# A change to a kernel

A Trainium2 kernel in raw Bass. Each change is traced through the code before it is run; then its result is given, and at the end why.

## The inputs

From the reference program:

~~~python
kernel_name = 'mk_xattn_seq_d1_seqx_r2_07db13'
_drawn_inputs = setup_inputs
def setup_inputs(seed: int=0):
    np.random.seed(seed)
    _w = jnp.asarray
    def _rec_inputs():
        import jax
        import jax.numpy as jnp
        _rk = jax.random.key(seed)
        x = -7.109e-05 + 0.9999 * jax.random.normal(jax.random.fold_in(_rk, 1), (8, 224, 512), jnp.float32)
        _lenS = 224 - jax.random.randint(jax.random.fold_in(_rk, 7), (8,), 0, max(1, 224 // 4) + 1, jnp.int32)
        _lenS2 = 750 - jax.random.randint(jax.random.fold_in(_rk, 8), (8,), 0, max(1, 750 // 4) + 1, jnp.int32)
        _ctx_1024P = jax.random.normal(jax.random.fold_in(_rk, 11), (8, 16, 512), jnp.float32)
        _ctx_1024c = jax.random.dirichlet(jax.random.fold_in(_rk, 511), 0.3 * jnp.ones((16,), jnp.float32), (8, 750))
        _ctx_1024t = jnp.einsum('bsk,bkd->bsd', _ctx_1024c, _ctx_1024P)
        _ctx_1024t = _ctx_1024t * jax.lax.rsqrt(jnp.mean(jnp.square(_ctx_1024t)) + 1e-12) * 0.953939
        ctx_1024 = -5.72187e-05 + 0.999849 * (_ctx_1024t + 0.3 * jax.random.normal(jax.random.fold_in(_rk, 611), (8, 750, 512), jnp.float32))
        return (x, ctx_1024)
    x, ctx_1024 = _rec_inputs()
    def _L0_xattn_setup():
        import jax, jax.numpy as jnp
        import numpy as np
        TOPK = 10
        NUM_HEADS = 16
        key = jax.random.key(seed)
        ks = jax.random.split(key, 8)
        B, N, S, D = (32, 1024, 1024, 512)
        sc = 1.0 / np.sqrt(D)
        return {'base_hidden': jax.random.normal(ks[0], (B, N, D), jnp.float32), 'scaffold_hidden': jax.random.normal(ks[1], (B, S, D), jnp.float32), 'in_proj_w': jax.random.normal(ks[2], (3 * D, D), jnp.float32) * sc, 'in_proj_b': jax.random.normal(ks[3], (3 * D,), jnp.float32) * 0.02, 'out_w': jax.random.normal(ks[4], (D, D), jnp.float32) * sc, 'out_b': jax.random.normal(ks[5], (D,), jnp.float32) * 0.02, 'score_w': jax.random.normal(ks[6], (1, D), jnp.float32) * sc, 'score_b': jax.random.normal(ks[7], (1,), jnp.float32) * 0.02}
    _L0_xattn_all = _L0_xattn_setup()
    _L0_xattn_in = {k: v for k, v in _L0_xattn_all.items() if k in ('in_proj_w', 'in_proj_b', 'out_w', 'out_b', 'score_w', 'score_b')}
    del _L0_xattn_all
    return {'x': x, 'ctx_1024': ctx_1024, 'L0_xattn_in_proj_w': _L0_xattn_in['in_proj_w'], 'L0_xattn_in_proj_b': _L0_xattn_in['in_proj_b'], 'L0_xattn_out_w': _L0_xattn_in['out_w'], 'L0_xattn_out_b': _L0_xattn_in['out_b'], 'L0_xattn_score_w': _L0_xattn_in['score_w'], 'L0_xattn_score_b': _L0_xattn_in['score_b']}
def setup_inputs(seed=0):
    import zlib
    import numpy as np
    out = dict(_drawn_inputs(seed))
    spreads = {}
    factors = {'L0_xattn_in_proj_b': 8.0, 'L0_xattn_out_b': 8.0}
    for name, (base, spread) in spreads.items():
        noise = np.random.default_rng([zlib.crc32(name.encode()), seed]).standard_normal(out[name].shape)
        drawn = base * np.exp(spread * noise) if base else spread * noise
        out[name] = jnp.asarray(drawn.astype(out[name].dtype))
    for name, factor in factors.items():
        out[name] = (out[name] * factor).astype(out[name].dtype)
    return out
~~~

## The kernel

This version passes the check below. Lines that stand in the diff are not repeated here, as marked.

~~~python
from contextlib import ExitStack
import concourse.bass as bass
from concourse import mybir
F32 = mybir.dt.float32
I32 = mybir.dt.int32
U32 = mybir.dt.uint32
# ... lines 7 to 13 stand in the diff
P = 128
DT = D // P
HPT = P // DH
S_T = 6
S_P = S // S_T
BANK_T = S_T // 2
X_P = N // 2
HQ = HEADS * TOPK
GROUPS = [(0, 2), (2, B)]
GB = max(b1 - b0 for b0, b1 in GROUPS)
# ... lines 24 to 30 stand in the diff
def build(nc, x, ctx_rows, ctx_cols, wq, wk, wv, wo, in_bias, out_b, score_w, score_b, out):
    x_rows = x.rearrange("b n d -> (b n) d")
    out_rows = out.rearrange("b n d -> (b n) d")
    x_pairs = x.rearrange("b (p j) d -> p b j d", j=2)
    out_pairs = out.rearrange("b (p j) d -> p b j d", j=2)
    stack = ExitStack()
    with stack:
        def sb(name, shape, dt=F32):
            return stack.enter_context(nc.sbuf_tensor(name, shape, dt))
        def ps(name, shape):
            return stack.enter_context(nc.psum_tensor(name, shape, F32))
        def sem(name):
            return stack.enter_context(nc.semaphore(name))
        x_sb = sb("x_sb", [X_P, B, 2, D])
        wq_sb = sb("wq_sb", [P, DT, D])
        wk_sb = sb("wk_sb", [P, DT, D])
        wv_sb = sb("wv_sb", [P, DT, D])
        wo_sb = sb("wo_sb", [P, DT, D])
        bias_sb = sb("bias_sb", [P, 3, DT])
        out_b_sb = sb("out_b_sb", [BQ, D])
        score_w_sb = sb("score_w_sb", [X_P, D])
        score_b_sb = sb("score_b_sb", [GB, 1])
        ctx_c = [sb(f"ctx_c{n}", [P, DT, S_T, S_P]) for n in range(2)]
        ctx_r = [sb(f"ctx_r{n}", [S_P, S_T, D]) for n in range(2)]
        ident = sb("ident", [P, P])
        ones = sb("ones", [P, P])
        own_batch = sb("own_batch", [GB, GB, TOPK])
        row_base_i = sb("row_base_i", [GB, len(GROUPS)], I32)
        row_base = sb("row_base", [GB, len(GROUPS)])
        products = [sb(f"product{j}", [X_P, D]) for j in range(2)]
        scores = sb("scores", [X_P, 2, B])
        score_rows = sb("score_rows", [GB, N])
        score_rest = sb("score_rest", [GB, N])
        top = sb("top", [GB, 16])
        top_idx = sb("top_idx", [GB, 16], U32)
        idx_diag = sb("idx_diag", [GB, len(GROUPS), BQ])
# ... lines 67 to 78 stand in the diff
        inv_sum = sb("inv_sum", [P, HQ])
        mix = sb("mix", [P, DT, HEADS, BQ])
        o_T = sb("o_T", [P, DT, BQ])
        y_sb = sb("y_sb", [BQ, D])
        logits_ps = [ps(f"logits_ps{n}", [P, 2, 512]) for n in range(2)]
# ... lines 84 to 90 stand in the diff
        ctx_c_in = [sem(f"ctx_c_in{n}") for n in range(2)]
        ctx_r_in = [sem(f"ctx_r_in{n}") for n in range(2)]
        consts_cleared, consts_done, vec_consts = sem("consts_cleared"), sem("consts_done"), sem("vec_consts")
        scored, scores_T, topk_step = sem("scored"), sem("scores_T"), sem("topk_step")
        idx_diag_done, idx_moved, idx_ready = sem("idx_diag_done"), sem("idx_moved"), sem("idx_ready")
        gathered = [sem(f"gathered{g}") for g in range(len(GROUPS))]
# ... lines 97 to 109 stand in the diff
            def load_cols(b, n):
                sp.dma_start(ctx_c[n][:, :, :, :], ctx_cols[b, :, :, :, :]).then_inc(ctx_c_in[n], 16)
            def load_rows(b, n):
                sp.dma_start(ctx_r[n][0:CTX_MAIN, :, :], ctx_rows[b, 0:CTX_MAIN, :, :]).then_inc(ctx_r_in[n], 16)
                sp.dma_start(ctx_r[n][CTX_MAIN:S_P, :, :], ctx_rows[b, CTX_MAIN:S_P, :, :]).then_inc(ctx_r_in[n], 16)
            def load_x(b0, b1):
                for b in range(b0, b1):
                    sp.dma_start(x_sb[:, b, :, :], x_pairs[:, b, :, :]).then_inc(x_in[b], 16)
            def copy_x(b):
                sp.dma_start(out_pairs[:, b, :, :], x_sb[:, b, :, :]).then_inc(x_copied, 16)
            load_x(*GROUPS[0])
            sp.dma_start(wq_sb[:, :, :], wq).then_inc(wq_in, 16)
            sp.dma_start(wk_sb[:, :, :], wk).then_inc(wk_in, 16)
            load_x(GROUPS[1][0], GROUPS[1][0] + 2)
            sp.wait_ge(gathered[0], 16)
            load_cols(0, 0)
            load_cols(1, 1)
            load_x(GROUPS[1][0] + 2, B)
            load_rows(0, 0)
# ... lines 129 to 142 stand in the diff
            sp.dma_start(wo_sb[:, :, :], wo).then_inc(wo_in, 16)
            sp.wait_ge(scattered, 16)
        @block.gpsimd
        def _(pool):
            pool.memset(ident[:, :], 0.0).then_inc(consts_cleared, 1)
            pool.memset(own_batch[:, :, :], 0.0).then_inc(consts_cleared, 1)
            pool.memset(idx_diag[:, :, :], 0.0).then_inc(consts_done, 1)
            pool.wait_ge(consts_cleared, 2)
            pool.affine_select(out=ident[:, :], in_=ident[:, :], compare_op=ALU.not_equal, fill=1.0,
                               base=0, pattern=[[-1, P]], channel_multiplier=1).then_inc(consts_done, 1)
            pool.affine_select(out=own_batch[:, :, :], in_=own_batch[:, :, :], compare_op=ALU.not_equal, fill=1.0,
                               base=0, pattern=[[-1, GB], [0, TOPK]], channel_multiplier=1).then_inc(consts_done, 1)
            pool.iota(row_base_i[:, :], pattern=[[GROUPS[1][0] * N, len(GROUPS)]], base=0, channel_multiplier=N)\
                .then_inc(consts_done, 1)
            def gather(g):
                pool.wait_ge(idx_ready, g + 1)
                pool.indirect_dma_start(out=picked[g][:, :], out_offset=None, in_=x_rows,
# ... lines 160 to 177 stand in the diff
                                    in_=y_sb[:, :], in_offset=None).then_inc(scattered, 16)
        @block.scalar
        def _(act):
            act.dma_start(score_w_sb[:, :], score_w.broadcast_to([X_P, D])).then_inc(score_w_in, 16)
            act.dma_start(score_b_sb[:, :], score_b.broadcast_to([GB, 1])).then_inc(score_b_in, 16)
# ... lines 183 to 209 stand in the diff
                dve.wait_ge(x_in[b], 16)
                for j in range(2):
                    if b:
                        dve.wait_ge(scored, 2 * b + j - 1)
                    nc.vector.tensor_tensor_reduce(
                        out=products[j][:, :], in0=x_sb[:, b, j, :], in1=score_w_sb[:, :], scale=1.0, scalar=0.0,
                        op0=ALU.mult, op1=ALU.add, accum_out=scores[:, j, b:b + 1]).then_inc(scored, 1)
            def link(ins, step):
                ins.then_inc(topk_step, 1)
                dve.wait_ge(topk_step, step)
            def choose_eight(g):
                nb = GROUPS[g][1] - GROUPS[g][0]
# ... lines 222 to 228 stand in the diff
                nc.vector.match_replace(score_rest[0:nb, :], top[0:nb, 0:8], score_rows[0:nb, :], LOWEST)\
                    .then_inc(topk_step, 1)
            def choose_rest(g):
                b0, b1 = GROUPS[g]
                nb = b1 - b0
                dve.wait_ge(topk_step, 6 * g + 4)
                link(nc.vector.max(top[0:nb, 8:16], score_rest[0:nb, :]), 6 * g + 5)
                link(nc.vector.max_index(top_idx[0:nb, 8:16], top[0:nb, 8:16], score_rest[0:nb, :]), 6 * g + 6)
                nc.vector.scalar_tensor_tensor(
                    out=idx_diag[0:nb, g, b0 * TOPK:b1 * TOPK].rearrange("p (b q) -> p b q", q=TOPK),
                    in0=top_idx[0:nb, 0:TOPK].unsqueeze(1).broadcast_to([nb, nb, TOPK]),
                    scalar=row_base[0:nb, g:g + 1], in1=own_batch[0:nb, 0:nb, :], op0=ALU.add, op1=ALU.mult)\
# ... lines 241 to 300 stand in the diff
                    nc.vector.tensor_tensor(o_T[:, e, :], heads_ps[e][:, 0:BQ],
                                            bias_sb[:, 2, e:e + 1].broadcast_to([P, BQ]), ALU.add).then_inc(o_done, 1)
            def finish_output():
                dve.wait_ge(out_b_in, 16)
                for half in range(2):
                    cols = slice(half * (D // 2), (half + 1) * (D // 2))
                    dve.wait_ge(y_ps, half + 1)
                    nc.vector.tensor_tensor(y_sb[:, cols], logits_ps[0][0:BQ, half, 0:D // 2], out_b_sb[:, cols],
                                            ALU.add).then_inc(y_done, 1)
            for g in range(len(GROUPS)):
                nc.vector.memset(q_diag[g][:, :, :, :, :], 0.0).then_inc(vec_consts, 1)
            nc.vector.memset(ones[:, :], 1.0).then_inc(vec_consts, 1)
            dve.wait_ge(consts_done, 4)
            nc.vector.tensor_copy(row_base[:, :], row_base_i[:, :]).then_inc(vec_consts, 1)
            dve.wait_ge(vec_consts, 4)
            dve.wait_ge(score_w_in, 16)
            score(0)
            score(1)
            dve.wait_ge(score_b_in, 16)
            choose_eight(0)
# ... lines 321 to 358 stand in the diff
            finish_heads()
            finish_output()
        @block.tensor
        def _(pe):
            def keep_warm(n):
                for _ in range(n):
                    nc.tensor.matmul(logits_ps[1][:, 1, 0:P], ones[:, :], ones[:, :], start=True, stop=True)
# ... lines 366 to 460 stand in the diff
                    for e in range(DT):
                        for t in range(2 * half, 2 * half + 2):
                            for h in range(HPT):
                                c = e * P + h * DH
                                last = nc.tensor.matmul(heads_ps[e][h * DH:(h + 1) * DH, 0:BQ], wv_sb[:, t, c:c + DH],
                                                        mix[:, t, e * HPT + h, :],
                                                        start=(t == 0), stop=(t == DT - 1), skip_group_check=True)
                        if half:
                            last.then_inc(o_ps, 1)
            def project_output():
                for half in range(2):
                    cols = slice(half * (D // 2), (half + 1) * (D // 2))
                    for e in range(DT):
                        if half == 0:
                            pe.wait_ge(o_done, e + 1)
                        last = nc.tensor.matmul(logits_ps[0][0:BQ, half, 0:D // 2], o_T[:, e, :], wo_sb[:, e, cols],
                                                start=(e == 0), stop=(e == DT - 1))
                    last.then_inc(y_ps, 1)
            pe.wait_ge(consts_done, 4)
            pe.wait_ge(vec_consts, 3)
            keep_warm(WARM_SCORES)
            transpose_scores(0)
            keep_warm(WARM_CHOICE)
            move_idx(0)
            keep_warm(WARM_GATHER)
            transpose_picked(0)
            keep_warm(2)
# ... lines 488 to 514 stand in the diff
def kernel(x, ctx_1024, L0_xattn_in_proj_w, L0_xattn_in_proj_b, L0_xattn_out_w, L0_xattn_out_b,
           L0_xattn_score_w, L0_xattn_score_b):
    import numpy as np
    import concourse.bacc as bacc
    from concourse.bass_utils import run_bass_kernel_spmd
    ctx = np.asarray(ctx_1024)
    in_w = np.asarray(L0_xattn_in_proj_w)
    def in_major(w):
        return w.reshape(D, DT, P).transpose(2, 1, 0)
    arrays = {
        "x": np.asarray(x),
        "ctx_rows": ctx.reshape(B, S_P, S_T, D),
        "ctx_cols": ctx.reshape(B, S_P, S_T, DT, P).transpose(0, 4, 3, 2, 1),
        "wq": in_major(in_w[0:D]),
        "wk": in_w[D:2 * D].reshape(DT, P, D).transpose(1, 0, 2),
        "wv": in_major(in_w[2 * D:3 * D]),
        "wo": in_major(np.asarray(L0_xattn_out_w)),
        "in_bias": np.asarray(L0_xattn_in_proj_b).reshape(3, DT, P).transpose(2, 0, 1),
        "out_b": np.asarray(L0_xattn_out_b).reshape(1, D),
        "score_w": np.asarray(L0_xattn_score_w).reshape(1, D),
        "score_b": np.asarray(L0_xattn_score_b).reshape(1, 1),
    }
    nc = bacc.Bacc("TRN2", target_bir_lowering=False, num_devices=1)
    feeds, args = {}, []
    for name, a in arrays.items():
        a = np.ascontiguousarray(a)
        feeds[name + "_dram"] = a
        args.append(nc.dram_tensor(name + "_dram", a.shape, mybir.dt.from_np(a.dtype), kind="ExternalInput").ap())
    out = nc.dram_tensor("out_dram", (B, N, D), F32, kind="ExternalOutput").ap()
    build(nc, *args, out)
    return run_bass_kernel_spmd(nc, [feeds], core_ids=[0]).results[0]["out_dram"]
~~~

## The check

Each version is built for the chip and then run in the instruction-level simulator with its race detector on. The run must end, and the outputs must be finite and agree with the reference within bounds. A version can fail by a data race, a semaphore race, a deadlock, NaN or inf, wrong values, a read of memory that it has not written, or a refusal by the build. The simulator fills memory that was never written with NaN and refuses most reads of bytes that still belong to an earlier tile.

## Change 1, to the kernel above

~~~diff
--- before.py
+++ after.py
@@ -7,7 +7,6 @@
 ALU = mybir.AluOpType
 ACT = mybir.ActivationFunctionType
 AX = mybir.AxisListType
-RMAX = bass.bass_isa.ReduceOp.max
 B, N, D, S = 8, 224, 512, 750
 HEADS, TOPK = 16, 10
 DH = D // HEADS
@@ -24,7 +23,8 @@
 BQ = B * TOPK
 SCALE = float(DH) ** -0.5
 LOWEST = -3.4028234663852886e38
-QK_STEPS = DT + 1
+QK_STEPS = DT
+HC = HPT * TOPK
 QK_UNITS = 2 * QK_STEPS
 WARM_SCORES, WARM_CHOICE, WARM_GATHER = 11, 14, 18
 CTX_MAIN = 120
@@ -67,12 +67,15 @@
         row_idx = [sb(f"row_idx{g}", [b1 * TOPK, 1], U32) for g, (b0, b1) in enumerate(GROUPS)]
         picked = [sb(f"picked{g}", [b1 * TOPK, D]) for g, (b0, b1) in enumerate(GROUPS)]
         picked_T = [sb(f"picked_T{g}", [P, DT, b1 * TOPK]) for g, (b0, b1) in enumerate(GROUPS)]
-        key_bias = sb("key_bias", [P, DT, P])
         q_diag = [sb(f"q_diag{g}", [P, DT, b1 - b0, HPT, TOPK])
                   for g, (b0, b1) in enumerate(GROUPS)]
         qk = sb("qk", [P, B, QK_STEPS, HQ])
         col_max = sb("col_max", [S_P, HQ])
-        all_max = sb("all_max", [S_P, HQ])
+        key_dot = sb("key_dot", [HC, B, DT])
+        head_max = sb("head_max", [HC, DT])
+        biased_max = sb("biased_max", [HC, DT])
+        head_shift = sb("head_shift", [HC, DT])
+        shift_diag = sb("shift_diag", [HC, DT, HC])
         shift = sb("shift", [S_P, HQ])
         probs = [sb(f"probs{n}", [S_P, S_T, HQ]) for n in range(2)]
         prob_sum = [sb(f"prob_sum{n}", [S_P, HQ]) for n in range(2)]
@@ -84,7 +87,9 @@
         mix_ps = [ps(f"mix_ps{n}", [P, 512]) for n in range(2)]
         misc_ps = [ps(f"misc_ps{n}", [P, 512]) for n in range(2)]
         heads_ps = [misc_ps[1][:, :], misc_ps[0][:, :], logits_ps[1][:, 0, :], logits_ps[1][:, 1, :]]
-        fold_ps = mix_ps + misc_ps
+        fold_ps = [mix_ps + misc_ps, [logits_ps[1][:, 0, :], logits_ps[1][:, 1, :]] + mix_ps]
+        max_T_ps = misc_ps[1]
+        shift_ps = misc_ps[0]
         x_in = [sem(f"x_in{b}") for b in range(B)]
         score_w_in, score_b_in, bias_in, out_b_in = sem("score_w_in"), sem("score_b_in"), sem("bias_in"), sem("out_b_in")
         wq_in, wk_in, wv_in, wo_in = sem("wq_in"), sem("wk_in"), sem("wv_in"), sem("wo_in")
@@ -97,13 +102,23 @@
         picked_T_ps, picked_T_done = sem("picked_T_ps"), sem("picked_T_done")
         q_ps, q_done = sem("q_ps"), sem("q_done")
         qk_ps, qk_done = sem("qk_ps"), sem("qk_done")
-        logits_done, max_done, max_step, shift_done = sem("logits_done"), sem("max_done"), sem("max_step"), sem("shift_done")
+        logits_done, max_done, max_T_done = sem("logits_done"), sem("max_done"), sem("max_T_done")
+        key_dot_ps, key_dot_done = sem("key_dot_ps"), sem("key_dot_done")
+        head_step, diag_done, shift_sum, shift_done = sem("head_step"), sem("diag_done"), sem("shift_sum"), sem("shift_done")
         shifted, exp_done, sum_done, den_done = sem("shifted"), sem("exp_done"), sem("sum_done"), sem("den_done")
         inv_done = sem("inv_done")
         mix_ready = [sem(f"mix_ready{n}") for n in range(2)]
         mix_out = [sem(f"mix_out{n}") for n in range(2)]
         o_ps, o_done, y_ps, y_done = sem("o_ps"), sem("o_done"), sem("y_ps"), sem("y_done")
         x_copied, scattered = sem("x_copied"), sem("scattered")
+        def scores_from(g):
+            return misc_ps[1][0:GROUPS[0][1], 0:N] if g == 0 else mix_ps[1][0:GROUPS[1][1] - GROUPS[1][0], 0:N]
+        def idx_from(g):
+            return misc_ps[1][0:GROUPS[0][1] * TOPK, N:N + 1] if g == 0 else logits_ps[0][0:BQ, 1, 0:1]
+        def key_dot_from(g):
+            nb = GROUPS[g][1] - GROUPS[g][0]
+            bank = logits_ps[1][:, 0, :] if g == 0 else misc_ps[1]
+            return bank[0:HC, 0:nb * DT].rearrange("p (b e) -> p b e", e=DT)
         block = stack.enter_context(nc.Block())
         @block.sync
         def _(sp):
@@ -129,14 +144,12 @@
             load_rows(1, 1)
             for b in range(B):
                 sp.wait_ge(x_in[b], 16)
-            with sp.Fori(0, B // 2 - 1) as i:
-                for n in range(2):
-                    b = i * 2 + (2 + n)
-                    sp.wait_ge(logits_done, i * 2 + (1 + n))
-                    load_cols(b, n)
-                    sp.wait_ge(mix_ready[1], i * 2 + (1 + n))
-                    load_rows(b, n)
-                    copy_x(i * 2 + n)
+            for b in range(2, B):
+                sp.wait_ge(logits_done, b - 1)
+                load_cols(b, b % 2)
+                sp.wait_ge(mix_ready[1], b - 1)
+                load_rows(b, b % 2)
+                copy_x(b - 2)
             copy_x(B - 2)
             copy_x(B - 1)
             sp.dma_start(wv_sb[:, :, :], wv).then_inc(wv_in, 16)
@@ -160,18 +173,7 @@
                                         in_offset=bass.IndirectOffsetOnAxis(ap=row_idx[g][:, 0:1], axis=0))\
                     .then_inc(gathered[g], 16)
             gather(0)
-            for b in range(B):
-                if b in (GROUPS[0][0], GROUPS[1][0]):
-                    pool.wait_ge(qk_done, QK_UNITS if b < GROUPS[1][0] else 2 * QK_UNITS)
-                pool.wait_ge(max_done, b + 1)
-                pool.wait_ge(shifted, b)
-                pool.tensor_tensor(col_max[:, :], col_max[:, :], qk[0:S_P, b, DT, :], ALU.add).then_inc(max_step, 1)
-                pool.wait_ge(max_step, b * 2 + 1)
-                pool.partition_all_reduce(all_max[:, :], col_max[:, :], S_P, RMAX).then_inc(max_step, 1)
-                pool.wait_ge(max_step, b * 2 + 2)
-                pool.tensor_tensor(shift[:, :], qk[0:S_P, b, DT, :], all_max[:, :], ALU.subtract).then_inc(shift_done, 1)
-                if b == 1:
-                    gather(1)
+            gather(1)
             pool.wait_ge(x_copied, 16 * B)
             pool.wait_ge(y_done, 2)
             pool.indirect_dma_start(out=out_rows, out_offset=bass.IndirectOffsetOnAxis(ap=row_idx[1][:, 0:1], axis=0),
@@ -183,27 +185,34 @@
             act.dma_start(bias_sb[:, :, :], in_bias).then_inc(bias_in, 16)
             def copy_queries(g):
                 b0, b1 = GROUPS[g]
+                picked_ps = misc_ps[1] if g == 0 else logits_ps[0][:, 0, :]
                 act.wait_ge(picked_T_ps, g + 1)
-                nc.scalar.activation(picked_T[g][:, :, :], misc_ps[1][:, 0:DT * b1 * TOPK]
+                nc.scalar.activation(picked_T[g][:, :, :], picked_ps[:, 0:DT * b1 * TOPK]
                                      .rearrange("p (t q) -> p t q", t=DT), ACT.Copy).then_inc(picked_T_done, 1)
                 for u in range(QK_UNITS):
                     half, step = u // QK_STEPS, u % QK_STEPS
                     act.wait_ge(qk_ps, g * QK_UNITS + u + 1)
                     nc.scalar.activation(
                         qk[:, b0:b1, step, half * (HQ // 2):(half + 1) * (HQ // 2)].rearrange("p b (e c) -> p e b c", e=2),
-                        fold_ps[u % 4][:, 0:HQ // 2 * (b1 - b0)].rearrange("p (e b c) -> p e b c", e=2, b=b1 - b0),
+                        fold_ps[g][u % 4][:, 0:HQ // 2 * (b1 - b0)].rearrange("p (e b c) -> p e b c", e=2, b=b1 - b0),
                         ACT.Copy).then_inc(qk_done, 1)
+            def copy_shift(b):
+                act.wait_ge(shift_sum, b + 1)
+                if b:
+                    act.wait_ge(shifted, 2 * b)
+                nc.scalar.activation(shift[:, :], shift_ps[0:S_P, HQ:2 * HQ], ACT.Copy).then_inc(shift_done, 1)
             def exponential(b, n):
-                act.wait_ge(shifted, b + 1)
-                nc.scalar.activation(probs[n][:, :, :], probs[n][:, :, :], ACT.Exp, scale=SCALE).then_inc(exp_done, 1)
+                for k in range(2):
+                    act.wait_ge(shifted, 2 * b + k + 1)
+                    part = probs[n][:, k * BANK_T:(k + 1) * BANK_T, :]
+                    nc.scalar.activation(part, part, ACT.Exp, scale=SCALE).then_inc(exp_done, 1)
             copy_queries(0)
             act.dma_start(out_b_sb[:, :], out_b.broadcast_to([BQ, D])).then_inc(out_b_in, 16)
-            exponential(0, 0)
-            exponential(1, 1)
-            copy_queries(1)
-            with act.Fori(1, B // 2) as i:
-                exponential(i * 2, 0)
-                exponential(i * 2 + 1, 1)
+            for b in range(B):
+                copy_shift(b)
+                exponential(b, b % 2)
+                if b == 1:
+                    copy_queries(1)
         @block.vector
         def _(dve):
             def score(b):
@@ -222,7 +231,7 @@
                 dve.wait_ge(scores_T, g + 1)
                 link(nc.vector.tensor_scalar(
                     score_rows[0:nb, :].rearrange("b (p j) -> b j p", j=2),
-                    misc_ps[1][0:nb, 0:N].rearrange("b (j p) -> b j p", j=2), score_b_sb[0:nb, 0:1], None, ALU.add),
+                    scores_from(g).rearrange("b (j p) -> b j p", j=2), score_b_sb[0:nb, 0:1], None, ALU.add),
                     6 * g + 1)
                 link(nc.vector.max(top[0:nb, 0:8], score_rows[0:nb, :]), 6 * g + 2)
                 nc.vector.max_index(top_idx[0:nb, 0:8], top[0:nb, 0:8], score_rows[0:nb, :]).then_inc(topk_step, 1)
@@ -241,60 +250,76 @@
                     .then_inc(idx_diag_done, 1)
             def move_idx(g):
                 dve.wait_ge(idx_moved, g + 1)
-                nc.vector.tensor_copy(row_idx[g][:, :], misc_ps[1][0:GROUPS[g][1] * TOPK, N:N + 1]).then_inc(idx_ready, 1)
+                nc.vector.tensor_copy(row_idx[g][:, :], idx_from(g)).then_inc(idx_ready, 1)
             def spread_queries(g):
                 b0, b1 = GROUPS[g]
                 nb = b1 - b0
                 for half in range(2):
+                    q_from = misc_ps[half] if g == 0 else logits_ps[0][:, 1 - half, :]
                     dve.wait_ge(q_ps, 2 * g + half + 1)
                     for h in range(HPT):
                         rows = slice(h * DH, (h + 1) * DH)
                         last = nc.vector.tensor_tensor(
                             q_diag[g][rows, 2 * half:2 * half + 2, :, h, :],
-                            misc_ps[half][rows, 0:2 * nb * TOPK].rearrange("p (t b q) -> p t b q", t=2, b=nb),
+                            q_from[rows, 0:2 * nb * TOPK].rearrange("p (t b q) -> p t b q", t=2, b=nb),
                             bias_sb[rows, 0, 2 * half:2 * half + 2].unsqueeze(2).unsqueeze(3)
                             .broadcast_to([DH, 2, nb, TOPK]), ALU.add)
                     last.then_inc(q_done, 1)
+            def copy_key_dot(g):
+                b0, b1 = GROUPS[g]
+                dve.wait_ge(key_dot_ps, g + 1)
+                nc.vector.tensor_copy(key_dot[:, b0:b1, :], key_dot_from(g)).then_inc(key_dot_done, 1)
             def tiles(n):
                 return logits_ps[n][0:S_P, :, 0:BANK_T * HQ].rearrange("p k (t c) -> p k t c", t=BANK_T)
             def find_max(b, n):
                 dve.wait_ge(logits_done, b + 1)
+                if b:
+                    dve.wait_ge(max_T_done, b)
                 nc.vector.tensor_reduce(col_max[:, :], tiles(n).rearrange("p k t c -> p c k t"), AX.XY, ALU.max)\
                     .then_inc(max_done, 1)
-            def subtract_max(b, n, waits_mix):
+            def find_shift(b):
+                dve.wait_ge(max_T_done, b + 1)
+                nc.vector.tensor_reduce(head_max[:, :], max_T_ps[0:HC, 0:DT * S_P].rearrange("p (e s) -> p e s", e=DT),
+                                        AX.X, ALU.max).then_inc(head_step, 1)
+                dve.wait_ge(key_dot_done, 1 if b < GROUPS[0][1] else 2)
+                dve.wait_ge(head_step, 3 * b + 1)
+                nc.vector.tensor_tensor(biased_max[:, :], head_max[:, :], key_dot[:, b, :], ALU.add).then_inc(head_step, 1)
+                dve.wait_ge(head_step, 3 * b + 2)
+                nc.vector.tensor_tensor(head_shift[:, :], key_dot[:, b, :], biased_max[:, :], ALU.subtract)\
+                    .then_inc(head_step, 1)
+                dve.wait_ge(head_step, 3 * b + 3)
+                if b:
+                    dve.wait_ge(shift_sum, b)
+                nc.vector.tensor_tensor(
+                    shift_diag[:, :, :], ident[0:HC, 0:HC].unsqueeze(1).broadcast_to([HC, DT, HC]),
+                    head_shift[:, :].unsqueeze(2).broadcast_to([HC, DT, HC]), ALU.mult).then_inc(diag_done, 1)
+            def subtract_max(b, n):
                 dve.wait_ge(shift_done, b + 1)
-                if waits_mix:
+                if b >= 2:
                     dve.wait_ge(mix_ready[1], b - 1)
-                nc.vector.tensor_tensor(
-                    probs[n][:, :, :].rearrange("p (k t) c -> p k t c", k=2), tiles(n),
-                    shift[:, :].unsqueeze(1).unsqueeze(2).broadcast_to([S_P, 2, BANK_T, HQ]), ALU.add)\
-                    .then_inc(shifted, 1)
-            def sum_probs(b, n, waits_den):
-                dve.wait_ge(exp_done, b + 1)
-                if waits_den:
+                for k in range(2):
+                    nc.vector.tensor_tensor(
+                        probs[n][:, k * BANK_T:(k + 1) * BANK_T, :], tiles(n)[:, k, :, :],
+                        shift[:, :].unsqueeze(1).broadcast_to([S_P, BANK_T, HQ]), ALU.add).then_inc(shifted, 1)
+            def sum_probs(b, n):
+                dve.wait_ge(exp_done, 2 * b + 2)
+                if b >= 2:
                     dve.wait_ge(den_done, b - 1)
                 nc.vector.tensor_reduce(prob_sum[n][:, :], probs[n][:, :, :].rearrange("p t c -> p c t"), AX.X, ALU.add)\
                     .then_inc(sum_done, 1)
             def invert(b):
                 dve.wait_ge(den_done, b + 1)
-                if not isinstance(b, int) or b:
+                if b:
                     dve.wait_ge(mix_out[1], b)
                 nc.vector.reciprocal(inv_sum[:, :], misc_ps[0][:, 0:HQ]).then_inc(inv_done, 1)
             def normalise(b, half):
                 dve.wait_ge(inv_done, b + 1)
                 dve.wait_ge(mix_ready[half], b + 1)
                 nc.vector.tensor_tensor(
-                    mix[:, 2 * half:2 * half + 2, :, bass.ds(b * TOPK, TOPK)],
+                    mix[:, 2 * half:2 * half + 2, :, b * TOPK:(b + 1) * TOPK],
                     mix_ps[half][:, 0:2 * HQ].rearrange("p (t h q) -> p t h q", t=2, h=HEADS),
                     inv_sum[:, :].rearrange("p (h q) -> p h q", h=HEADS).unsqueeze(1).broadcast_to([P, 2, HEADS, TOPK]),
                     ALU.mult).then_inc(mix_out[half], 1)
-            def batch(b, n, waits=True):
-                find_max(b, n)
-                subtract_max(b, n, waits)
-                invert(b - 1)
-                normalise(b - 1, 0)
-                normalise(b - 1, 1)
-                sum_probs(b, n, waits)
             def finish_heads():
                 for e in range(DT):
                     dve.wait_ge(o_ps, e + 1)
@@ -321,38 +346,43 @@
             choose_rest(0)
             move_idx(0)
             dve.wait_ge(bias_in, 16)
-            nc.vector.tensor_copy(key_bias[:, :, :], bias_sb[:, 1, :].unsqueeze(2).broadcast_to([P, DT, P]))\
-                .then_inc(vec_consts, 1)
             spread_queries(0)
-            score(2)
-            score(3)
-            score(4)
-            score(5)
+            copy_key_dot(0)
+            for b in range(GROUPS[1][0], B - 2):
+                score(b)
             find_max(0, 0)
-            score(6)
-            score(7)
-            subtract_max(0, 0, False)
+            find_shift(0)
+            score(B - 2)
+            score(B - 1)
+            subtract_max(0, 0)
             choose_eight(1)
             find_max(1, 1)
+            find_shift(1)
             choose_rest(1)
-            sum_probs(0, 0, False)
+            sum_probs(0, 0)
+            subtract_max(1, 1)
             move_idx(1)
-            subtract_max(1, 1, False)
             invert(0)
             normalise(0, 0)
-            sum_probs(1, 1, False)
             normalise(0, 1)
+            sum_probs(1, 1)
             invert(1)
             normalise(1, 0)
             normalise(1, 1)
             spread_queries(1)
+            copy_key_dot(1)
             find_max(2, 0)
-            subtract_max(2, 0, True)
-            sum_probs(2, 0, True)
-            with dve.Fori(1, B // 2 - 1) as i:
-                batch(i * 2 + 1, 1)
-                batch(i * 2 + 2, 0)
-            batch(B - 1, 1)
+            find_shift(2)
+            subtract_max(2, 0)
+            for b in range(3, B):
+                sum_probs(b - 1, (b - 1) % 2)
+                find_max(b, b % 2)
+                find_shift(b)
+                subtract_max(b, b % 2)
+                invert(b - 1)
+                normalise(b - 1, 0)
+                normalise(b - 1, 1)
+            sum_probs(B - 1, (B - 1) % 2)
             invert(B - 1)
             normalise(B - 1, 0)
             normalise(B - 1, 1)
@@ -366,95 +396,127 @@
             def transpose_scores(g):
                 b0, b1 = GROUPS[g]
                 pe.wait_ge(scored, 2 * b1)
-                if g:
-                    pe.wait_ge(qk_done, QK_UNITS)
                 for j in range(2):
-                    last = nc.tensor.transpose(misc_ps[1][0:b1 - b0, j * X_P:(j + 1) * X_P],
+                    last = nc.tensor.transpose(scores_from(g)[:, j * X_P:(j + 1) * X_P],
                                                scores[:, j, b0:b1], ident[0:X_P, 0:X_P])
                 last.then_inc(scores_T, 1)
             def move_idx(g):
                 pe.wait_ge(idx_diag_done, g + 1)
+                if g:
+                    pe.wait_ge(shifted, 2)
                 for k in range(g + 1):
                     b0, b1 = GROUPS[k]
-                    last = nc.tensor.matmul(misc_ps[1][0:GROUPS[g][1] * TOPK, N:N + 1],
-                                            idx_diag[0:b1 - b0, k, 0:GROUPS[g][1] * TOPK], ones[0:b1 - b0, 0:1],
-                                            start=(k == 0), stop=(k == g))
+                    last = nc.tensor.matmul(idx_from(g), idx_diag[0:b1 - b0, k, 0:GROUPS[g][1] * TOPK],
+                                            ones[0:b1 - b0, 0:1], start=(k == 0), stop=(k == g))
                 last.then_inc(idx_moved, 1)
             def transpose_picked(g):
                 nq = GROUPS[g][1] * TOPK
+                picked_ps = misc_ps[1] if g == 0 else logits_ps[0][:, 0, :]
                 pe.wait_ge(gathered[g], 16)
-                if g:
-                    pe.wait_ge(qk_done, g * QK_UNITS)
                 for t in range(DT):
-                    last = nc.tensor.transpose(misc_ps[1][:, t * nq:(t + 1) * nq], picked[g][:, t * P:(t + 1) * P],
+                    last = nc.tensor.transpose(picked_ps[:, t * nq:(t + 1) * nq], picked[g][:, t * P:(t + 1) * P],
                                                ident[0:nq, 0:nq])
                 last.then_inc(picked_T_ps, 1)
             def project_queries(g):
                 b0, b1 = GROUPS[g]
                 nq = (b1 - b0) * TOPK
+                if g:
+                    pe.wait_ge(idx_ready, 2)
                 pe.wait_ge(picked_T_done, g + 1)
-                if g:
-                    pe.wait_ge(inv_done, 2)
                 for half in range(2):
+                    q_to = misc_ps[half] if g == 0 else logits_ps[0][:, 1 - half, :]
                     for k in range(2):
                         e = 2 * half + k
                         for t in range(DT):
-                            last = nc.tensor.matmul(misc_ps[half][:, k * nq:(k + 1) * nq], wq_sb[:, t, e * P:(e + 1) * P],
+                            last = nc.tensor.matmul(q_to[:, k * nq:(k + 1) * nq], wq_sb[:, t, e * P:(e + 1) * P],
                                                     picked_T[g][:, t, b0 * TOPK:b1 * TOPK], start=(t == 0), stop=(t == DT - 1))
                     last.then_inc(q_ps, 1)
             def fold_keys(g):
                 w = HPT * TOPK * (GROUPS[g][1] - GROUPS[g][0])
                 pe.wait_ge(q_done, 2 * g + 1)
+                if g:
+                    pe.wait_ge(shifted, 2 * GROUPS[0][1])
                 for u in range(QK_UNITS):
                     half, step = u // QK_STEPS, u % QK_STEPS
                     if u >= 4:
                         pe.wait_ge(qk_done, g * QK_UNITS + u - 3)
-                    elif u < 2 and g:
-                        pe.wait_ge(mix_out[u], GROUPS[0][1])
-                    if u == 3:
+                    elif u >= 2 and g:
+                        pe.wait_ge(mix_out[u - 2], GROUPS[0][1])
+                    if half == 1 and step == 0:
                         pe.wait_ge(q_done, 2 * g + 2)
                     for k in range(2):
                         e = 2 * half + k
-                        keys = wk_sb[:, e, step * P:(step + 1) * P] if step < DT else key_bias[:, e, :]
-                        last = nc.tensor.matmul(fold_ps[u % 4][:, k * w:(k + 1) * w], keys,
+                        last = nc.tensor.matmul(fold_ps[g][u % 4][:, k * w:(k + 1) * w], wk_sb[:, e, step * P:(step + 1) * P],
                                                 q_diag[g][:, e, :, :, :].rearrange("p b h q -> p (b h q)"),
                                                 start=True, stop=True)
                     last.then_inc(qk_ps, 1)
-            def logits(b, n, use, waits_slot, between=None):
-                pe.wait_ge(ctx_c_in[n], use * 16 + 16)
-                if waits_slot:
-                    pe.wait_ge(shifted, b - 1)
+            def dot_key_bias(g):
+                pe.wait_ge(bias_in, 16)
+                pe.wait_ge(q_done, 2 * g + 2)
+                for b in range(GROUPS[g][1] - GROUPS[g][0]):
+                    for e in range(DT):
+                        last = nc.tensor.matmul(key_dot_from(g)[:, b, e:e + 1],
+                                                q_diag[g][:, e, b, :, :].rearrange("p h q -> p (h q)"),
+                                                bias_sb[:, 1, e:e + 1], start=True, stop=True)
+                last.then_inc(key_dot_ps, 1)
+            def transpose_max(b):
+                pe.wait_ge(max_done, b + 1)
+                if b:
+                    pe.wait_ge(head_step, 3 * b - 2)
+                if b == GROUPS[1][0]:
+                    pe.wait_ge(key_dot_done, 2)
+                for e in range(DT):
+                    last = nc.tensor.transpose(max_T_ps[0:HC, e * S_P:(e + 1) * S_P], col_max[:, e * HC:(e + 1) * HC],
+                                               ident[0:S_P, 0:S_P])
+                last.then_inc(max_T_done, 1)
+            def spread_shift(b):
+                pe.wait_ge(diag_done, b + 1)
+                if b:
+                    pe.wait_ge(shift_done, b)
+                if b >= GROUPS[1][0]:
+                    pe.wait_ge(inv_done, 2 if b == GROUPS[1][0] else b - 1)
+                nc.tensor.matmul(shift_ps[0:S_P, HQ:2 * HQ], ones[0:HC, 0:S_P],
+                                 shift_diag[:, :, :].rearrange("p e c -> p (e c)"), start=True, stop=True)\
+                    .then_inc(shift_sum, 1)
+            def sum_rows(b, n, shifts):
+                pe.wait_ge(sum_done, b + 1)
+                pe.wait_ge(shift_done, shifts)
+                if b:
+                    pe.wait_ge(inv_done, b)
+                nc.tensor.matmul(misc_ps[0][:, 0:HQ], ones[0:S_P, :], prob_sum[n][:, :], start=True, stop=True)\
+                    .then_inc(den_done, 1)
+            def logits(b, n, between):
+                pe.wait_ge(ctx_c_in[n], (b // 2) * 16 + 16)
+                if b >= 2:
+                    pe.wait_ge(shifted, 2 * b - 2)
                 for t in range(S_T):
                     for f in range(DT):
+                        if t * DT + f in between:
+                            between[t * DT + f]()
                         last = nc.tensor.matmul(
                             logits_ps[n][0:S_P, t // BANK_T, (t % BANK_T) * HQ:(t % BANK_T + 1) * HQ],
                             ctx_c[n][:, f, t, :], qk[:, b, f, :], start=(f == 0), stop=(f == DT - 1))
-                    if between is not None and t == S_T // 2:
-                        between()
                 last.then_inc(logits_done, 1)
-            def weigh(b, n, use, between=None):
-                pe.wait_ge(ctx_r_in[n], use * 32 + 32)
-                pe.wait_ge(exp_done, b + 1)
+            def weigh(b, n, between):
+                pe.wait_ge(ctx_r_in[n], (b // 2) * 32 + 32)
+                pe.wait_ge(exp_done, 2 * b + 2)
                 for half in range(2):
-                    if not isinstance(b, int) or b:
+                    if b:
                         pe.wait_ge(mix_out[half], b)
+                    elif half:
+                        pe.wait_ge(topk_step, 7)
                     for f in range(2):
                         for t in range(S_T):
                             c = (2 * half + f) * P
+                            at = (2 * half + f) * S_T + t
+                            if at in between:
+                                between[at]()
                             last = nc.tensor.matmul(mix_ps[half][:, f * HQ:(f + 1) * HQ], ctx_r[n][:, t, c:c + P],
                                                     probs[n][:, t, :], start=(t == 0), stop=(t == S_T - 1))
                     last.then_inc(mix_ready[half], 1)
-                    if half == 0:
-                        if between is not None:
-                            between()
-                        pe.wait_ge(sum_done, b + 1)
-                        if not isinstance(b, int) or b:
-                            pe.wait_ge(inv_done, b)
-                        nc.tensor.matmul(misc_ps[0][:, 0:HQ], ones[0:S_P, :], prob_sum[n][:, :],
-                                         start=True, stop=True).then_inc(den_done, 1)
             def project_values():
                 pe.wait_ge(wv_in, 16)
-                pe.wait_ge(shifted, B)
+                pe.wait_ge(shifted, 2 * B)
                 pe.wait_ge(inv_done, B)
                 for half in range(2):
                     pe.wait_ge(mix_out[half], B)
@@ -488,27 +550,28 @@
             pe.wait_ge(wq_in, 16)
             project_queries(0)
             pe.wait_ge(wk_in, 16)
-            pe.wait_ge(vec_consts, 5)
             fold_keys(0)
-            keep_warm(2)
-            pe.wait_ge(qk_done, QK_UNITS - 1)
-            logits(0, 0, 0, False)
-            logits(1, 1, 0, False, between=lambda: transpose_scores(1))
-            weigh(0, 0, 0, between=lambda: move_idx(1))
-            weigh(1, 1, 0, between=lambda: transpose_picked(1))
+            dot_key_bias(0)
+            pe.wait_ge(qk_done, QK_UNITS)
+            logits(0, 0, {})
+            pe.wait_ge(key_dot_done, 1)
+            logits(1, 1, {6: lambda: transpose_max(0), 13: lambda: spread_shift(0), 20: lambda: transpose_scores(1)})
+            weigh(0, 0, {6: lambda: transpose_max(1), 13: lambda: spread_shift(1), 20: lambda: sum_rows(0, 0, 2)})
+            move_idx(1)
+            weigh(1, 1, {20: lambda: sum_rows(1, 1, 2)})
+            transpose_picked(1)
             project_queries(1)
             fold_keys(1)
-            pe.wait_ge(qk_done, 2 * QK_UNITS - 1)
-            pe.wait_ge(idx_ready, 2)
-            logits(2, 0, 1, True)
-            with pe.Fori(1, B // 2 - 1) as i:
-                logits(i * 2 + 1, 1, i, True)
-                weigh(i * 2, 0, i)
-                logits(i * 2 + 2, 0, i + 1, True)
-                weigh(i * 2 + 1, 1, i)
-            logits(B - 1, 1, B // 2 - 1, True)
-            weigh(B - 2, 0, B // 2 - 1)
-            weigh(B - 1, 1, B // 2 - 1)
+            dot_key_bias(1)
+            pe.wait_ge(qk_done, 2 * QK_UNITS)
+            logits(2, 0, {})
+            logits(3, 1, {6: lambda: transpose_max(2), 13: lambda: spread_shift(2)})
+            for b in range(2, B - 1):
+                weigh(b, b % 2, {6: lambda: transpose_max(b + 1), 14: lambda: spread_shift(b + 1),
+                                 18: lambda: sum_rows(b, b % 2, b + 2)})
+                if b + 2 < B:
+                    logits(b + 2, b % 2, {})
+            weigh(B - 1, (B - 1) % 2, {12: lambda: sum_rows(B - 1, (B - 1) % 2, B)})
             project_values()
             pe.wait_ge(wo_in, 16)
             project_output()
~~~

### Trace

1. The hunks, in diff order.
   - `RMAX` goes.
   - `QK_STEPS` goes from DT+1 = 5 to 4, so `QK_UNITS` goes from 10 to 8. `HC` = 4*10 = 40.
   - SBUF: `key_bias` and `all_max` go. `key_dot`, `head_max`, `biased_max`, `head_shift` and `shift_diag` come.
   - PSUM: `fold_ps` becomes a list per group. `max_T_ps` = `misc_ps[1]`, `shift_ps` = `misc_ps[0]`.
   - New semaphores, and the helpers `scores_from`, `idx_from`, `key_dot_from`.
   - Sync: the `Fori` is unrolled over b = 2..7.
   - Pool: the max and shift work is removed.
   - Scalar: `copy_shift` comes, and `exponential` is split into two halves.
   - Vector: `find_shift` and `copy_key_dot` come, `subtract_max` is split, and the batch order is unrolled.
   - Tensor: other banks for group 1. `fold_keys` moves its second `q_done` wait. New: `dot_key_bias`, `transpose_max`, `spread_shift`, `sum_rows`, and `between` tables.

2. Space and widths. SBUF per partition loses 2048 B (`key_bias`), 640 B (`all_max`) and 8*160*4 = 5120 B (`qk`), and gains under 1 KiB, so it shrinks. `max_T_ps` uses 4*125 = 500 columns of 512. A group 1 fold uses 2*240 = 480 columns, and a group 0 fold uses 2*80 = 160. All fit one bank.

3. Sync loop. For b = 2, `logits_done` >= 1 frees `ctx_c[0]` after logits(0), and `mix_ready[1]` >= 1 frees `ctx_r[0]`. For b = 7, the counts 6 and 6 refer to batch 5. This closes.

4. Group 0 before the fold. `project_queries(0)` writes `misc_ps[0]` for half 0 and `misc_ps[1]` for half 1, 2*nq = 40 columns each, and increments `q_ps` to 1 and then 2. The vector engine runs `spread_queries(0)`. Half 0 reads `misc_ps[0]` with four `tensor_tensor` and sets `q_done` to 1. Half 1 reads `misc_ps[1]` with four more and sets `q_done` to 2.

5. `fold_keys(0)`. It opens with `pe.wait_ge(q_done, 2 * g + 1)`, that is 1. Targets come from `fold_ps[0]` = `mix_ps + misc_ps`: u = 0 is `mix_ps[0]`, u = 1 is `mix_ps[1]`, u = 2 is `misc_ps[0]`, u = 3 is `misc_ps[1]`. Does each target have its last reader finished?
   - u = 0, 1: neither bank has an earlier user in the printed lines.
   - u = 2: the half 0 reads of `misc_ps[0]` are covered by `q_done` >= 1.
   - u = 3: the half 1 reads of `misc_ps[1]` need `q_done` >= 2. The removed line `if u == 3:` made that wait. The new line is `if half == 1 and step == 0:`. With `QK_STEPS` = 4, half becomes 1 at u = 4, so u = 3 is issued without it.

6. Does something else order u = 3 after those reads? The branch `if u >= 4` waits on `qk_done` only from u = 4, and `elif u >= 2 and g` is false for g = 0. `wk_in` is a DMA count, unrelated to the vector engine. `picked_T_done` belongs to the scalar engine. The old `vec_consts` wait for 5 came before the spread and is gone. `q_ps` orders PE writes before vector reads, not vector reads before later PE writes. Nothing closes it. The fold writes columns 0:160 of `misc_ps[1]` on all partitions, while the half 1 spread reads columns 0:40 there. They share bytes as well as a bank. After `q_done` reaches 1, the vector engine has four instructions to run while the PE has only six matmuls before the first u = 3 matmul. The Trainium skill's page on PSUM calls a TensorE write beside a VectorE access of one bank and quadrant a collision.

7. Later units of group 0. u = 4 waits `qk_done` 1 and `q_done` 2, which suits `q_diag` rows for e = 2, 3. The data operand is therefore guarded, and only the bank at u = 3 is not.

8. Group 1 fold. `fold_ps[1]` = `logits_ps[1]` banks 0 and 1, then `mix_ps`. `shifted` >= 4 frees `logits_ps[1]`. u = 2, 3 wait `mix_out[0]` and `mix_out[1]` >= 2. The group 1 queries sit in `logits_ps[0]`, disjoint from every fold target, so the late `q_done` wait is harmless here. The move of that wait suits group 1 only.

9. Group 1 indices. `transpose_scores(1)` writes `mix_ps[1]`, and weigh(0) half 1 waits `topk_step` >= 7, which is the read by `choose_eight(1)`. `move_idx(1)` writes `logits_ps[0]` bank 1 after `shifted` >= 2. Query half 0 reuses bank 1 after `idx_ready` >= 2, and half 1 reuses bank 0 after `picked_T_done` >= 2. These close.

10. `misc_ps[0]` shared by shift and sum. spread_shift(3) in weigh(2) waits `shift_done` 3 and `inv_done` 2, so all readers of the bank are finished. sum_rows(2) waits `shift_done` 4 and `inv_done` 2. For b = 7, sum_rows waits `shift_done` 8 and `inv_done` 7. Each matmul is a single start/stop group, so cleared bits do no harm. `max_T_ps` is reused after `head_step` >= 3b-2, its only reader, and for b = 2 after `key_dot_done` 2.

11. Deadlock. For weigh(2): index 6 needs `max_done` 4, from find_max(3) after logits(3), already queued. Index 14 needs `diag_done` 4, from find_shift(3), which needs only index 6. Index 18 needs `shift_done` 4, from copy_shift(3), which needs `shifted` 6 and index 14. logits(4) needs `shifted` 6. In the prologue, weigh(0) at index 20 needs sum_probs(0), whose predecessor find_shift(1) needs index 6 of the same weigh. No cycle.

12. Arithmetic. `head_shift` = dot - (max + dot), and the dropped key bias is constant per head and query, so the softmax is unchanged. `key_dot` for batches 2..7 is written before find_shift(2).

13. Weighing. The banks, counts and order elsewhere hold. The one fault is at fold unit 3 of group 0, where the PE overwrites `misc_ps[1]` with no wait on the half 1 spread that reads it. The missing edge exists on every schedule, so the race detector is expected to report a data race there, ahead of any wrong value it could cause.

Verdict before the run: it fails with a data race (chance of passing: 4 in 100).

### Result

The version failed with a data race.

~~~text
PsumBankConflict: PSUM bank conflict (core 0): DVE READ(misc_ps1) and the earlier PE WRITE(misc_ps1) both use PSUM bank 7, partitions 0-31, and nothing orders them: the earlier instruction is PE instruction #76 and engine DVE is only synchronized with PE instructions through #68.
Prior Instruction I-668 :  PE Matmult out=[dt.float32@misc_ps1_set+80:[[512, 128], [1, 80]]] in=[dt.float32@q_diag0_set+80:[[320, 128], [1, 80]], dt.float32@wk_sb_set+896:[[2048, 128], [1, 128]]] start_tensor_calc=True stop_tensor_calc=True tile_size=(128, 128) tile_position=(0, 0)  update:S[qk_ps]++1
Current Instruction I-281 : DVE TensorTensor wait:S[q_ps]>=2 out=[dt.float32@q_diag0_set+160:[[320, 32], [40, 4], [1, 10]]] in=[dt.float32@misc_ps1_set:[[512, 32], [1, 40]], dt.float32@bias_sb_set+2:[[12, 32], [1, 2], [0, 2], [0, 10]]] op=AluOpType.add 
~~~

## Trying a fix

Steps 5 and 6 found this fault. PE instruction #76, writing misc_ps1 with wk_sb_set+896, is fold_keys(0) at u = 3; the DVE read waiting on S[q_ps]>=2 is spread_queries(0), half 1. The repair must wait for q_done 2 before u = 3.

~~~diff
--- before.py
+++ after.py
@@ -443,5 +443,5 @@
                     elif u >= 2 and g:
                         pe.wait_ge(mix_out[u - 2], GROUPS[0][1])
-                    if half == 1 and step == 0:
+                    if u == 3:
                         pe.wait_ge(q_done, 2 * g + 2)
                     for k in range(2):
~~~

At u = 3 the wait for q_done 2 now precedes the write of misc_ps[1], and it still precedes u = 4, which reads the second half of q_diag. The spread needs only q_ps 2, already issued, so no deadlock arises; group 1 merely waits for 4 one unit earlier. No space or count changes. The remaining risk is a later fault in the new bank sharing that this early stop hid; its printed waits recount cleanly. Chance of passing: 90 in 100.

The patched version passed the check.

The run confirms that waiting for `q_done` 2 before unit 3 closes the conflict and that the later waits close; the patched version was not run on a chip. The patch cures the fault. In group 1 the wait comes one unit earlier than needed, since unit 3 there targets `mix_ps[1]` and reads only the first half of `q_diag[1]`, which `q_done` 3 covers.

## Why change 1 failed

The deciding rule is the Trainium skill's PSUM rule: a TensorE write and a VectorE read must not meet in one bank and quadrant, even at disjoint columns. Before the change, `if u == 3:` protected the bank there and, being earlier than half 1, the `q_diag` operands too. A chip can be harmed, by a collision or by unread queries being overwritten, when the timings meet (not run).

The trace in hindsight. Steps 5 and 6 decided it, and their count of six matmuls against four vector reads holds.

Step 11 is false where it says find_shift(3) "needs only index 6". It also waits on `key_dot_done` >= 2 and `shift_sum` >= 3. The latter is met by spread_shift(2), placed in logits(3) earlier on the PE, so the absence of a cycle stands.

No second fault showed. The patched version's pass settles, for the simulator, the doubts about deadlock, bank reuse and arithmetic in steps 8 to 12. It does not settle them for a chip.

To carry over. When a loop's step count changes and a wait's condition is rewritten to follow the operand, list what else that wait protected. Check for each unit that the last reader of its rotating PSUM target bank has finished.
